# A change to a kernel

A Trainium2 kernel in Tile. Each change is traced through the code before it is run; then its result is given, and at the end why.

## The kernel

This version passes the check below. Parts that the changes do not touch are left out, as marked.

~~~python
from contextlib import ExitStack, contextmanager
import numpy as np
import concourse.bass as bass
import concourse.tile as tile
from concourse import mybir
from concourse._compat import with_exitstack
F32 = mybir.dt.float32
F16 = mybir.dt.float16
BF16 = mybir.dt.bfloat16
I32 = mybir.dt.int32
AF = mybir.ActivationFunctionType
ALU = mybir.AluOpType
AX = mybir.AxisListType
P = 128
D = 128
LN_EPS = 1e-5
BN_EPS = 1e-5
G = 8
W = 152
AHEAD = 3
BEHIND = 1
CB = 4
KG = 65
UE = 256
UT = UE // P
UG = P * G // UE
WC = 256
WOVER = 32
QB = 7
class Plan:
    def __init__(self, n_nodes: int, n_edges: int):
        self.n_nodes, self.n_edges = n_nodes, n_edges
        self.windows, u = [], 0
        while u < UG * KG:
            n = 1
            while u + n < UG * KG and self.reach(u * UE, (u + n + 1) * UE) <= WC:
                n += 1
            self.windows.append((u, n))
            u += n
    def reach(self, a: int, b: int) -> float:
        nodes = self.n_nodes * ((b / self.n_edges) ** 2 - (a / self.n_edges) ** 2)
        return nodes * (1 + 4 / (b - a) ** 0.5) + 2
    def below(self, e: int) -> int:
        q = e / self.n_edges
        return int(self.n_nodes * (q * q - 8 * q * (q * (1 - q) / self.n_edges) ** 0.5)) - 1
    def above(self, e: int) -> int:
        q = e / self.n_edges
        return int(self.n_nodes * (q * q + 8 * q * (q * (1 - q) / self.n_edges) ** 0.5)) + 2
    def unit(self, u: int) -> int:
        return min(WOVER, int(2 * np.ceil(self.reach(u * UE, (u + 1) * UE) / 2)))
    def group(self, s: int) -> int:
        b = min((s + 1) * P * G, self.n_edges)
        return min(W, int(8 * np.ceil(self.reach(s * P * G, b) / 8)))
def runs(widths):
    first = 0
    for i in range(1, len(widths) + 1):
        if i == len(widths) or widths[i] != widths[first]:
            yield first, i - first, widths[first]
            first = i
@with_exitstack
def gnn_kernel(ctx: ExitStack, tc: tile.TileContext, t: dict, out: bass.AP):
    nc = tc.nc
    x, src, dst, edge_attr = t["x"], t["src"], t["dst"], t["edge_attr_128"]
    N, E = x.shape[0], src.shape[0]
    NB = -(-N // P)
    NF = N // P
    assert N % P and E % G == 0
    GE = P * G
    NGF = E // GE
    RP = (E - NGF * GE) // G
    assert RP > 0
    NG = NGF + 1
    assert NG <= P and KG < NGF
    NCH = -(-NB // CB)
    NX = N // P
    LX = max(q for q in range(1, 7) if NX % q == 0)
    NW = -(-N // W)
    NU, NUA = KG * UG, NG * UG
    NT = KG * G
    NQ = -(-NB // QB)
    assert NB == NQ * QB
    plan = Plan(N, E)
    windows = plan.windows
    window_of = {u: c for c, (a, n) in enumerate(windows) for u in range(a, a + n)}
    pairs = [min(2, len(windows) - c) for c in range(0, len(windows), 2)]
    CODES = NB * max(plan.unit(u) for u in range(NU))
    MID = CODES // 2
    const = ctx.enter_context(tc.tile_pool(name="const", bufs=1))
    big = ctx.enter_context(tc.tile_pool(name="big", bufs=1))
    dram = ctx.enter_context(tc.tile_pool(name="dram", bufs=1, space=bass.MemoryType.DRAM))
    ps_e = ctx.enter_context(tc.tile_pool(name="ps_e", bufs=2, space=bass.MemoryType.PSUM))
    ps_c = ctx.enter_context(tc.tile_pool(name="ps_c", bufs=1, space=bass.MemoryType.PSUM))
    psum = ctx.enter_context(ExitStack())
    ps_a = psum.enter_context(tc.tile_pool(name="ps_a", bufs=3, space=bass.MemoryType.PSUM))
    ps_n = psum.enter_context(tc.tile_pool(name="ps_n", bufs=1, space=bass.MemoryType.PSUM))
    small = ctx.enter_context(tc.tile_pool(name="small", bufs=3))
    work = ctx.enter_context(tc.tile_pool(name="work", bufs=3))
    edge = ctx.enter_context(tc.tile_pool(name="edge", bufs=3))
    acc = big.tile([P, N + WC], F32)
    srcs = big.tile([P, NG * G], I32)
    dloc = big.tile([P, NG, G], F32)
    slo = big.tile([P, NT], F32)
    code = big.tile([P, NT], F32)
    brow = const.tile([1, NG], I32)
    hrow = const.tile([1, len(windows)], I32)
    urow = const.tile([1, NU], I32)
    wrow = const.tile([1, NG], I32)
    total = const.tile([1, 1], I32)
    tables = [dram.tile([N, D], F32, name=f"table{i}") for i in range(4)]
    resid = dram.tile([N, D], F32, name="resid")
    counts = [dram.tile([P, NQ, n, QB, WC], F16, name=f"counts{c}") for c, n in enumerate(pairs)]
    def chunks():
        for c in range(NCH):
            b0 = c * CB
            n0 = b0 * P
            yield c, b0, n0, min(CB * P, N - n0)
    def rows_io(eng, view, tl, b0, w, store):
        n0, nb = b0 * P, w // P
        pairs = []
        if nb:
            pairs.append((view[n0 : n0 + nb * P].rearrange("(b p) d -> p b d", p=P), tl[:, :nb, :]))
        if w % P:
            pairs.append((view[n0 + nb * P : n0 + w], tl[: w % P, nb, :]))
        for d, s in pairs:
            eng.dma_start(d, s) if store else eng.dma_start(s, d)
    def load_nodes(view, b0, w):
        xs = work.tile([P, CB, D], F32, name="xs", bufs=4)
        if w % P:
            nc.vector.memset(xs[:, w // P, :], 0.0)
        rows_io(nc.sync, view, xs, b0, w, False)
        return xs
    def by_group(pool, v, name):
        a = pool.tile([NG, GE], I32, name=name)
        m = NGF // 32 * 32
        nc.vector.memset(a[m:], -1)
        nc.sync.dma_start(a[:m], v[: m * GE].rearrange("(g e) -> g e", e=GE))
        nc.sync.dma_start(a[m:NGF], v[m * GE : NGF * GE].rearrange("(g e) -> g e", e=GE))
        nc.sync.dma_start(a[NGF:, : E - NGF * GE], v[NGF * GE :].rearrange("(o e) -> o e", o=1))
        return a
    depth = [0]
    @contextmanager
    def in_order(*more_engines):
        with ExitStack() as stack:
            if not depth[0]:
                stack.enter_context(tc.manual_schedule(engines={
                    mybir.EngineType.DVE, mybir.EngineType.PE, mybir.EngineType.Activation,
                    *more_engines}))
            depth[0] += 1
            yield
            depth[0] -= 1
# ... lines 151 to 153 left out
    pre = first.enter_context(tc.tile_pool(name="prep", bufs=1))
    def first_rows(v):
        return (v[: P * NX].rearrange("(p b) d -> p b d", p=P),
                v[P * NX :].rearrange("(p b) d -> p b d", b=1))
    x_rows, x_over = first_rows(x)
    table_rows, table_over = first_rows(tables[0])
    x_first = pre.tile([P, NX, D], F32)
    x_last = pre.tile([N - P * NX, 1, D], F32)
# ... lines 162 to 168 left out
    chunk_ends = [n0 + w for _, _, n0, w in chunks()]
    def reached(end, places, edges):
        return next((at for at in places if plan.below(at * edges) >= end), None)
    gine_ends = {e: reached(e, range(1, NG), GE) for e in chunk_ends}
# ... lines 173 to 175 left out
    diff = const.tile([P, P], I32)
    nc.gpsimd.iota(diff, pattern=[[1, P]], base=0, channel_multiplier=-1)
    ident = const.tile([P, P], F32)
    nc.vector.tensor_scalar(ident, diff, 0.0, None, op0=ALU.is_equal)
    ident16 = const.tile([P, P], F16)
    nc.vector.tensor_copy(ident16, ident)
    ident_b = const.tile([P, P], BF16)
    nc.vector.tensor_copy(ident_b, ident)
    iota = const.tile([P, W], F32)
    nc.gpsimd.iota(iota, pattern=[[1, W]], base=0, channel_multiplier=0,
                   allow_small_or_imprecise_dtypes=True)
    numbers = ps_c.tile([P, 2 * 512], F32)
    cols = numbers[:, 2 * 512 - W :]
    nc.vector.tensor_copy(cols, iota)
    more = const.tile([P, NW], F32)
    nc.gpsimd.iota(more, pattern=[[W, NW]], base=W, channel_multiplier=0,
                   allow_small_or_imprecise_dtypes=True)
    ones = const.tile([1, P], F32)
    nc.vector.memset(ones, 1.0)
    eps_ln = const.tile([P, 1], F32)
    nc.vector.memset(eps_ln, LN_EPS)
    eps_bn = const.tile([P, 1], F32)
    nc.vector.memset(eps_bn, BN_EPS)
    nc.vector.memset(acc[:, N:], 0.0)
    def bank_a():
        return ps_a.tile([P, 512], F32, name="pa")
    def bank_e():
        return ps_e.tile([P, 512], F32, name="pe")
    def bank_n():
        return ps_n.tile([P, 512], F32, name="pn")
    def norm(xs, store):
        n, nb = xs.shape[0], xs.shape[1]
        st = small.tile([P, 6, 6], F32, name="st")
        mv = small.tile([P, 6, 2], F32, name="mv")
        for j in range(nb):
            nc.vector.bn_stats(st[:n, j, :], xs[:, j, :])
        for j in range(nb):
            nc.vector.bn_aggr(mv[:n, j, :], st[:n, j, :])
        rs = small.tile([P, 2, 6], F32, name="rs")
        nc.scalar.activation(rs[:n, 0, :nb], mv[:n, :nb, 1], AF.Sqrt, bias=eps_ln[:n], scale=1.0)
        def finish():
            nc.vector.reciprocal(rs[:n, 0, :nb], rs[:n, 0, :nb])
            nc.vector.scalar_tensor_tensor(rs[:n, 1, :nb], mv[:n, :nb, 0], -1.0, rs[:n, 0, :nb],
                                           op0=ALU.mult, op1=ALU.mult)
            for j in range(nb):
                bias, scale = rs[:n, 1, j : j + 1], rs[:n, 0, j : j + 1]
                if j < (nb + 1) // 2:
                    nc.scalar.activation(xs[:, j, :], xs[:, j, :], AF.Relu, bias=bias, scale=scale)
                else:
                    nc.gpsimd.tensor_scalar(xs[:, j, :], xs[:, j, :], scale, bias, op0=ALU.mult,
                                            op1=ALU.add)
            if nb > 1:
                late = xs[:, (nb + 1) // 2 :]
                nc.gpsimd.tensor_scalar_max(late, late, 0.0)
            store()
        return finish
    def product(bank, w_t, rhs, w):
        p = bank()
        nc.tensor.matmul(p[:, :w], w_t, rhs, start=True, stop=True)
        return p[:, :w]
    def rows_of(bank, z, w):
        pt = bank().rearrange("p (b d) -> p b d", d=D)
        for j in range(-(-w // P)):
            n = min(P, w - j * P)
            nc.tensor.transpose(pt[:n, j, :], z[:, j * P : j * P + n], ident)
        return pt
    def parts_of(w):
        if w // P:
            yield P, slice(0, w // P)
        if w % P:
            yield w % P, slice(w // P, w // P + 1)
    def staged(*stages, over=None):
        with in_order():
            steps = Steps(stages)
            for chunk in list(chunks()) if over is None else over:
                steps.begin(chunk)
                steps.step()
            steps.end()
    class Steps:
        def __init__(self, stages):
            self.stages, self.under_way = stages, []
        def begin(self, chunk):
            self.under_way.append([chunk, 0, None])
        def step(self):
            for at in reversed(self.under_way):
                at[2] = self.stages[at[1]](*at[0], at[2])
                at[1] += 1
            self.under_way = [at for at in self.under_way if at[1] < len(self.stages)]
        def end(self):
            while self.under_way:
                self.step()
    cols16 = numbers[:, : 2 * 512 - W].bitcast(F16)
    assert CODES <= cols16.shape[-1]
    row = const.tile([P, 1], F32)
    nc.gpsimd.iota(row, pattern=[[0, 1]], base=-MID, channel_multiplier=1,
                   allow_small_or_imprecise_dtypes=True)
    for b in range(0, CODES, P):
        n = min(P, CODES + CODES % 2 - b)
        blk = small.tile([P, P], F16, name="blk")
        nc.vector.tensor_scalar(blk, ident, 0.0, float(b), op0=ALU.mult, op1=ALU.add)
        nc.vector.tensor_scalar(blk, blk, row, None, op0=ALU.add)
        nc.tensor.transpose(cols16[:, b : b + n], blk[:n], ident16[:n, :n])
    def transposed(f, j, step, n):
        p_t = bank_a()
        v = f[:n, j : j + (P - 1) * step + 1 : step]
        nc.tensor.transpose(p_t[:, :n], v, ident[:n, :n])
        return p_t[:, :n]
    sg = pre.tile([NG, GE], F32)
    nc.vector.tensor_copy(sg, si)
    for j in range(G):
        nc.vector.tensor_scalar_max(srcs_g[:, :, j], transposed(sg, j, G, NG), 0.0)
    def norm_first(b, got):
        if b < NX:
            xs, to = x_first[:, b : b + LX], table_rows[:, b : b + LX]
        else:
            xs, to = x_last[:], table_over
        return norm(xs, lambda: nc.sync.dma_start(to, xs))
    staged(norm_first, lambda b, finish: finish(), over=[(b,) for b in range(0, NX + 1, LX)])
    with tc.tile_pool(name="prep2", bufs=1) as pre2:
        dg = pre.tile([NG, GE], F32)
        nc.vector.tensor_copy(dg, di)
        high = pre2.tile([NG, GE], F32)
        nc.vector.tensor_scalar(high, dg, 0.0, 1.0e6, op0=ALU.is_lt, op1=ALU.mult)
        nc.vector.tensor_add(high, high, dg)
        ends = pre2.tile([NG, 3 + 2 * UG], F32)
# ... lines 301 to 305 left out
        steps = pre2.tile([NG, GE - 1], F32)
        nc.vector.tensor_tensor(steps, high[:, 1:], high[:, : GE - 1], ALU.subtract)
        nc.vector.tensor_reduce(ends[:, 2:3], steps, AX.X, ALU.min)
        span = pre2.tile([NG, 1], F32)
        nc.vector.tensor_tensor(span, ends[:, 1:2], ends[:, 0:1], ALU.subtract)
        reach = pre2.tile([NG, NW], F32)
        extra = pre2.tile([NG, 1], F32)
        nc.vector.tensor_scalar(reach, more[:NG, :], span, None, op0=ALU.is_le, op1=ALU.add,
                                accum_out=extra)
        def in_rows(cols, name):
            p_r = bank_e()
            for i, col in enumerate(cols):
                nc.tensor.matmul(p_r[:1, i * NG : (i + 1) * NG], col, ident[:NG, :NG],
                                 start=True, stop=True)
            r = pre2.tile([1, len(cols), NG], F32, name=name)
            nc.vector.tensor_copy(r.rearrange("o c g -> o (c g)"), p_r[:1, : len(cols) * NG])
            return r
# ... lines 323 to 325 left out
        lo_u = pre2.tile([1, NUA], F32)
        nc.vector.tensor_copy(lo_u.rearrange("o (g h) -> o g h", h=UG), lo_r.rearrange("o h g -> o g h"))
        hi_u = pre2.tile([1, NUA], F32)
# ... lines 329 to 332 left out
        room = pre2.tile([1, NUA], F32)
        diff_r = pre2.tile([1, NUA], F32)
        bad = pre2.tile([1, 7], F32)
        def worst(i, n):
            nc.vector.tensor_reduce(bad[:, i : i + 1], diff_r[:, :n], AX.X, ALU.max)
# ... lines 338 to 347 left out
        first_u = pre2.tile([1, NU], F32)
# ... lines 349 to 364 left out
        for i, (u, end) in enumerate(early):
# ... lines 366 to 370 left out
        some = pre2.tile([1, 1], F32)
# ... lines 372 to 375 left out
        def spread(r, n):
            p_b = bank_e()
            nc.tensor.matmul(p_b[:, :n], ones, r, start=True, stop=True)
            return p_b[:, :n]
        base_all = pre2.tile([P, NG], F32)
# ... lines 381 to 383 left out
        def by_tile(f, name):
            v = pre2.tile([P, KG, G], F32, name=name)
            for j in range(G):
                nc.vector.tensor_copy(v[:, :, j], transposed(f, j * P, 1, KG))
            return v
        s_t = by_tile(sg, "s_t").rearrange("p g j -> p (g j)")
        d_t = by_tile(dg, "d_t")
        block_i = pre2.tile([P, NT], I32)
        nc.vector.tensor_copy(block_i, s_t)
        nc.vector.tensor_scalar(block_i, block_i, 7, None, op0=ALU.arith_shift_right)
        block = pre2.tile([P, NT], F32)
# ... lines 395 to 407 left out
    vrows = const.tile([12, D], F32)
    at, r = {}, 0
# ... lines 410 to 413 left out
        at[name] = r
# ... lines 415 to 417 left out
    vcols = const.tile([P, 12], F32)
    nc.vector.tensor_copy(vcols, p_v[:, :12])
    def vec(name, layer=0):
        return vcols[:, at[name] + layer : at[name] + layer + 1]
    w0 = {}
    for name in ("L0_gnn_W1", "L0_gnn_W2"):
        w0[name] = const.tile([D, 2, D], F32, name=name)
        nc.sync.dma_start(w0[name], t[name].rearrange("l i o -> i l o"))
    w1 = {}
    for name in ("w1a", "w1b", "w2a", "w2b"):
        raw = small.tile([D, D], F32, name="wraw")
# ... lines 429 to 431 left out
        w1[name] = const.tile([D, D], F32, name=name)
        nc.vector.tensor_copy(w1[name], p_w[:, :D])
    own = {}
    for name in ("eps1", "eps2"):
        e = t["L1_gnn_" + name]
        own[name] = const.tile([P, 1], F32, name=name)
        nc.sync.dma_start(own[name], bass.AP(tensor=e.tensor, offset=e.offset, ap=[[0, P], [1, 1]]))
        nc.vector.tensor_scalar_add(own[name], own[name], 1.0)
    setup.close()
    full = edge_attr[: NGF * GE].rearrange("(g p j) d -> g p (j d)", p=P, j=G)
    rest = edge_attr[NGF * GE :].rearrange("(p j) d -> p (j d)", j=G)
    def load_rows(pool, g, n):
        rows = pool.tile([P, G, D], F32, name="rows", bufs=AHEAD + 2)
        to = rows.rearrange("p g d -> p (g d)")
        if n < P:
            nc.sync.dma_start(to[:n], rest)
        elif isinstance(g, int):
            nc.sync.dma_start(to, full[g])
        else:
            nc.sync.dma_start(to, full[bass.ds(g, 1)].rearrange("o p f -> (o p) f"))
        return rows
    def gather(table, n, idx):
        g = edge.tile([P, G, D], F32, name="g", bufs=8)
        for j in range(G):
            nc.gpsimd.indirect_dma_start(
                out=g[:n, j, :], out_offset=None, in_=table,
                in_offset=bass.IndirectOffsetOnAxis(ap=idx[:n, j : j + 1], axis=0))
        return g
    def places(dl, w):
        onehot = edge.tile([P, G, W], F32, name="onehot")[:, :, :w]
        nc.vector.tensor_tensor(onehot, cols[:, None, :w].to_broadcast([P, G, w]),
                                dl[:, :, None].to_broadcast([P, G, w]), ALU.is_equal)
        return onehot
    def sums(g, n, onehot, rows):
        if rows is not None:
            nc.vector.tensor_add(g[:n], g[:n], rows[:n])
            nc.scalar.activation(g[:n], g[:n], AF.Relu)
        pe = bank_e()[:, : onehot.shape[-1]]
        for j in range(G):
            nc.tensor.matmul(pe, g[:n, j, :], onehot[:n, j, :], start=j == 0, stop=j == G - 1)
        return pe
    class Places:
        def __init__(self, row, most):
            self.row, self.most, self.got = row, most, {}
        def ready(self, s):
            if s not in self.got:
                e = min(s + 8, self.row.shape[-1])
                _, got = nc.values_load_multi_w_load_instructions(
                    self.row[0:1, s:e], engines=[mybir.EngineType.DVE], min_val=0, max_val=self.most)
                self.got = dict(zip(range(s, e), got))
        def at(self, s, w):
            self.ready(s)
            return bass.ds(self.got[s], w)
    class Columns(Places):
        def __init__(self, bases):
            super().__init__(bases, N)
            self.late = []
        def add(self, s, sums):
            a = acc[:, self.at(s, sums.shape[-1])]
            nc.vector.tensor_add(a, a, sums)
        def later(self, s, sums, behind):
            self.late.append((s, sums))
            while len(self.late) > behind:
                self.add(*self.late.pop(0))
    class Counter:
        def __init__(self, pool, zero):
            self.pool, self.zero = pool, zero
            self.at = Places(urow, WC - 1)
            self.wins, self.late, self.chores = {}, [], []
            for c in range(2):
                self.clear(c)
            while self.chores:
                self.chores.pop(0)()
        def clear(self, c):
            if c < len(windows):
                win = self.wins[c] = self.pool.tile([P, NB, WC + WOVER], F16, name="win", bufs=2)
                flat = win.rearrange("p b w -> p (b w)").bitcast(F32)
                n = flat.shape[-1] // NQ
                for q in range(NQ):
                    self.chores.append(lambda v=flat[:, q * n : (q + 1) * n], n=n: nc.scalar.copy(
                        v, self.zero.to_broadcast([P, n])))
        def store(self, c):
            to = counts[c // 2][:, :, c % 2]
            v = self.wins[c].rearrange("p (q b) w -> p q b w", b=QB)[:, :, :, :WC]
            for q in range(NQ):
                self.chores.append(lambda q=q: nc.sync.dma_start(to[:, q], v[:, q]))
        def flush(self):
            while self.late:
                u, b, n, w, pa = self.late.pop(0)
                v = self.wins[window_of[u]][:, b : b + n, self.at.at(u, w)]
                nc.vector.tensor_add(v, v, pa[:, : n * w].rearrange("p (b w) -> p b w", w=w))
        def count(self, u):
            w = plan.unit(u)
            width = NB * w
            los, ats = [], []
            for j in range(UT):
                col = u * UT + j
                lo_j = self.pool.tile([P, P], F16, name="lo_j", bufs=2 * UT)
                nc.vector.tensor_scalar(lo_j, cols16[:, MID : MID + P], slo[:, col : col + 1], None,
                                        op0=ALU.is_equal)
                at_j = self.pool.tile([P, CODES], F16, name="at_j", bufs=2 * UT)
                nc.vector.tensor_scalar(at_j[:, :width], cols16[:, :width], code[:, col : col + 1],
                                        None, op0=ALU.is_equal)
                los.append(lo_j)
                ats.append(at_j)
            self.at.ready(max(u - 1, 0))
            self.flush()
            most = 512 // w
            per = -(-NB // -(-NB // most))
            for b in range(0, NB, per):
                n = min(per, NB - b)
                pa = bank_a()
                for j in range(UT):
                    nc.tensor.matmul(pa[:, : n * w], los[j], ats[j][:, b * w : (b + n) * w],
                                     start=j == 0, stop=j == UT - 1)
                self.late.append((u, b, n, w, pa))
            c = window_of[u]
            a, n = windows[c]
            if u == a and c:
                self.store(c - 1)
            if u == a + n // 2 and c:
                self.clear(c + 1)
            for _ in range(2 if u + 1 < a + n else len(self.chores)):
                if self.chores:
                    self.chores.pop(0)()
        def end(self):
            self.flush()
            self.store(len(windows) - 1)
            while self.chores:
                self.chores.pop(0)()
    def begin(table):
        for c, b0, n0, w in chunks():
            h = load_nodes(table, b0, w)
            pt = bank_a()
            for j in range(-(-w // P)):
                nc.tensor.transpose(pt[:, j * P : (j + 1) * P], h[:, j, :], ident)
            nc.scalar.copy(acc[:, n0 : n0 + w], pt[:, :w])
    def split(table, xp):
        def high(c, b0, n0, w, got):
            h = load_nodes(table, b0, w)
            b = slice(b0, b0 - (-w // P))
            nc.scalar.copy(xp[0][:, b], h[:, : -(-w // P)])
            return h[:, : -(-w // P)], b
        def middle(c, b0, n0, w, got):
            h, b = got
            nc.vector.tensor_tensor(h, h, xp[0][:, b], ALU.subtract)
            nc.scalar.copy(xp[1][:, b], h)
            return got
        def low(c, b0, n0, w, got):
            h, b = got
            nc.vector.tensor_tensor(xp[2][:, b], h, xp[1][:, b], ALU.subtract)
        staged(high, middle, low)
    def begin_of_parts(c, b0, n0, w, xp, scale):
        pt = bank_e()
        for j in range(-(-w // P)):
            for i in range(3):
                nc.tensor.matmul(pt[:, j * P : (j + 1) * P], xp[i][:, b0 + j, :], ident_b,
                                 start=i == 0, stop=i == 2)
        nc.scalar.activation(acc[:, n0 : n0 + w], pt[:, :w], AF.Copy, scale=scale)
    def gine_edges(pool, l, counter, nodes):
        table = tables[l]
        with in_order():
            if l == 0:
                begin(table)
            rows = {}
            steps, rest = Steps(nodes), list(chunks())
            cs = Columns(brow)
            half = min((a for a, _ in windows), key=lambda a: abs(2 * a - NU))
            first, last = (0, half) if l == 0 else (half, NU)
            u = first
            for s in range(NG):
                n = P if s < NGF else RP
                for r in range(s if s else 0, min(s + AHEAD + 1, NG)):
                    if r not in rows:
                        rows[r] = load_rows(pool, r, P if r < NGF else RP)
                g = gather(table, n, srcs[:, s * G : (s + 1) * G])
                onehot = places(dloc[:, s, :], plan.group(s))
                while u < last and (u - first) * (NG - 2) < (s + 1) * (last - first):
                    counter.count(u)
                    u += 1
                cs.ready(max(s - BEHIND, 0))
                cs.later(s, sums(g, n, onehot, rows.pop(s)), BEHIND)
                rows[s] = None
                steps.step()
                ready = gine_ends[rest[0][2] + rest[0][3]]
                if ready is not None and ready <= s + 1 - BEHIND:
                    steps.begin(rest.pop(0))
            counter.flush()
            while cs.late:
                cs.add(*cs.late.pop(0))
            for chunk in rest:
                steps.begin(chunk)
                steps.step()
            steps.end()
            if l:
                counter.end()
        anew(table, None, pool, nodes)
    def gin_edges(pool, l, nodes):
        table = tables[2 + l]
        xp = [pool.tile([P, NB, D], BF16, name=f"xp{i}") for i in range(3)]
        split(table, xp)
        with in_order():
            steps, rest = Steps(nodes), list(chunks())
            cs, ch = Columns(brow), Columns(hrow)
            pieces = [(c, q) for c in range(len(pairs)) for q in range(NQ)]
            own_terms = list(chunks()) if l == 0 else []
            done = 0
            def begin_nodes(s):
                c = done // NQ
                u = windows[2 * c][0] if c < len(pairs) else NU
                for chunk in list(rest):
                    end = chunk[2] + chunk[3]
                    counted, gathered = counted_ends[end], gine_ends[end]
                    by_counts = counted is not None and u >= counted
                    by_groups = gathered is not None and s >= gathered and (
                        u == NU or chunk[2] >= gathered_from)
# ... lines 648 to 652 left out
            def piece(c, q):
                nonlocal pa
                n = pairs[c]
                piece_t = pool.tile([P, QB * 2 * WC], F16, name="piece", bufs=5)
                flat = piece_t[:, : n * QB * WC]
                nc.sync.dma_start(flat, counts[c][:, q].rearrange("p n b w -> p (n b w)"))
                v = flat.rearrange("p (n b w) -> p n b w", b=QB, w=WC)
                if q == 0:
                    pa = bank_a()[:, : n * WC].rearrange("p (n w) -> p n w", w=WC)
                if q == NQ - 1:
                    ch.ready(2 * c)
                for b in range(QB):
                    for i in range(3):
                        nc.tensor.matmul(pa, xp[i][:, q * QB + b, :], v[:, :, b, :],
                                         start=q + b + i == 0,
                                         stop=q == NQ - 1 and b == QB - 1 and i == 2)
                if q == NQ - 1:
                    for k in range(n):
                        ch.add(2 * c + k, pa[:, k, :])
            def pieces_to(n):
                nonlocal done
                while done < min(n, len(pieces)):
                    piece(*pieces[done])
                    done += 1
                    for _ in range(5):
                        if own_terms:
                            begin_of_parts(*own_terms.pop(0), xp, own[f"eps{l + 1}"])
            for s in range(KG, NG):
                n = P if s < NGF else RP
                g = gather(table, n, srcs[:, s * G : (s + 1) * G])
                onehot = places(dloc[:, s, :], plan.group(s))
                pieces_to(max(3, -(-(s - KG + 1) * len(pieces) // (NG - KG - 1))))
                cs.ready(max(s - BEHIND, KG))
                cs.later(s, sums(g, n, onehot, None), BEHIND)
                steps.step()
                begin_nodes(s + 1 - BEHIND)
            while cs.late:
                cs.add(*cs.late.pop(0))
            for chunk in rest:
                steps.begin(chunk)
                steps.step()
            steps.end()
        anew(table, own[f"eps{l + 1}"], None, nodes)
    def anew(table, scale, pool, nodes):
        def own_term(rows, n, n0):
            h = work.tile([P, CB, D], F32, name="xs", bufs=4)
            nc.sync.dma_start(h[:n, 0, :], rows)
            pt = bank_a()
            nc.tensor.transpose(pt[:, :n], h[:n, 0, :], ident[:n, :n])
            to = acc[:, n0 : n0 + n] if isinstance(n0, int) else acc[:, bass.ds(n0, n)]
            nc.scalar.activation(to, pt[:, :n], AF.Copy, scale=1.0 if scale is None else scale)
        def of_windows(g, n):
            col = g * G
            idx = small.tile([P, G], I32, name="idx")
            dl = small.tile([P, G], F32, name="dl")
            if isinstance(g, int):
                nc.vector.tensor_copy(idx, srcs[:, col : col + G])
                nc.vector.tensor_scalar_add(dl, dloc[:, g, :], float(W))
                at_g = slice(g, g + 1)
            else:
                nc.vector.tensor_copy(idx, srcs[:, bass.ds(col, G)])
                nc.vector.tensor_scalar_add(
                    dl, dloc.rearrange("p g j -> p (g j)")[:, bass.ds(col, G)], float(W))
                at_g = bass.ds(g, 1)
            k = nc.values_load(wrow[0:1, at_g], min_val=1, max_val=NW)
            b = nc.values_load(brow[0:1, at_g], engines=[mybir.EngineType.DVE],
                               min_val=0, max_val=N)
            with tc.For_i(0, k) as i:
                nc.vector.tensor_scalar_add(dl, dl, -float(W))
                g_t = gather(table, n, idx)
                pe = sums(g_t, n, places(dl, W), load_rows(pool, g, n) if pool is not None else None)
                at_c = nc.s_assert_within(b + i * W, min_val=0, max_val=N)
                a = acc[:, bass.ds(at_c, W)]
                nc.vector.tensor_add(a, a, pe)
        with tc.If(nc.values_load(total[0:1, 0:1], min_val=0, max_val=1) > 0):
            with tc.For_i(0, NF) as b:
                own_term(table[bass.ds(b * P, P), :], P, b * P)
            own_term(table[NF * P :, :], N - NF * P, NF * P)
            with tc.For_i(0, NGF) as g:
                of_windows(g, P)
            of_windows(NGF, RP)
            staged(*nodes)
    def batch_norm(l):
        st = small.tile([P, NCH, 6], F32, name="bst")
        def first(c, b0, n0, w, got):
            p = product(bank_n, w0["L0_gnn_W1"][:, l, :], acc[:, n0 : n0 + w], w)
            nc.vector.bn_stats(st[:, c, :], p)
            nc.scalar.copy(acc[:, n0 : n0 + w], p)
        def end():
            mv = small.tile([P, 2], F32, name="bmv")
            nc.vector.bn_aggr(mv, st.rearrange("p c s -> p (c s)"))
            bn = small.tile([P, 5], F32, name="bn")
            nc.scalar.activation(bn[:, 0:1], mv[:, 1:2], AF.Sqrt, bias=eps_bn, scale=1.0)
            nc.vector.reciprocal(bn[:, 1:2], bn[:, 0:1])
            nc.vector.tensor_mul(bn[:, 2:3], bn[:, 1:2], vec("L0_gnn_gamma", l))
            nc.vector.tensor_add(bn[:, 3:4], mv[:, 0:1], vec("L0_gnn_b1", l))
            nc.vector.tensor_tensor(bn[:, 3:4], vec("L0_gnn_b1", l), bn[:, 3:4], ALU.subtract)
            nc.vector.tensor_mul(bn[:, 4:5], bn[:, 3:4], bn[:, 2:3])
            nc.vector.tensor_add(bn[:, 4:5], bn[:, 4:5], vec("L0_gnn_beta", l))
            return bn[:, 2:3], bn[:, 4:5]
        return (first,), end
    def store_rows(table, pt, b0, w):
        h = work.tile([P, CB, D], F32, name="h")
        for n, b in parts_of(w):
            nc.vector.tensor_copy(h[:n, b, :], pt[:n, b, :])
        rows_io(nc.sync, table, h, b0, w, True)
    def add_rows(xs, pt, w):
        for n, b in parts_of(w):
            nc.vector.tensor_add(xs[:n, b, :], xs[:n, b, :], pt[:n, b, :])
    def gine_nodes(l, scale, bias):
        def scaled(c, b0, n0, w, got):
            y = work.tile([P, CB * P], F32, name="y", bufs=2)
            nc.scalar.activation(y[:, :w], acc[:, n0 : n0 + w], AF.Relu, bias=bias, scale=scale)
            return y
        def second(c, b0, n0, w, y):
            p = product(bank_e, w0["L0_gnn_W2"][:, l, :], y[:, :w], w)
            z = acc[:, n0 : n0 + w] if l == 0 else work.tile([P, CB * P], F32, name="z", bufs=2)[:, :w]
            nc.scalar.activation(z, p, AF.Relu, bias=vec("L0_gnn_b2", l))
            return z
        def rows(c, b0, n0, w, z):
            return rows_of(bank_a, z, w)
        def residual(c, b0, n0, w, pt):
            xs = load_nodes(x, b0, w)
            add_rows(xs, pt, w)
            rows_io(nc.sync, resid, xs, b0, w, True)
            return norm(xs[:, : -(-w // P)],
                        lambda: rows_io(nc.sync, tables[2], xs, b0, w, True))
        if l == 0:
            staged(scaled, second, rows,
                   lambda c, b0, n0, w, pt: store_rows(tables[1], pt, b0, w))
        else:
            staged(scaled, second, rows, residual, lambda c, b0, n0, w, finish: finish())
    with tc.tile_pool(name="gine", bufs=1) as gine:
        zero = gine.tile([P, 1], F32)
        nc.vector.memset(zero, 0.0)
        counter = Counter(gine, zero)
        for l in range(2):
            stages, end = batch_norm(l)
            gine_edges(gine, l, counter, stages)
            gine_nodes(l, *end())
    psum.close()
    ps_a = psum.enter_context(tc.tile_pool(name="ps_p", bufs=2, space=bass.MemoryType.PSUM))
    ps_n = psum.enter_context(tc.tile_pool(name="ps_m", bufs=2, space=bass.MemoryType.PSUM))
    def gin_nodes(l):
        k = str(l + 1)
        def hidden(c, b0, n0, w, got):
            p = product(bank_n, w1[f"w{k}a"], acc[:, n0 : n0 + w], w)
            y = work.tile([P, CB * P], F32, name="y", bufs=2)
            nc.scalar.activation(y[:, :w], p, AF.Relu, bias=vec(f"L1_gnn_b{k}a"))
            return y
        def second(c, b0, n0, w, y):
            p = product(bank_n, w1[f"w{k}b"], y[:, :w], w)
            z = work.tile([P, CB * P], F32, name="z", bufs=2)[:, :w]
            nc.scalar.activation(z, p, AF.Identity if l else AF.Relu, bias=vec(f"L1_gnn_b{k}b"))
            if l == 0:
                nc.scalar.activation(acc[:, n0 : n0 + w], z, AF.Copy, scale=own["eps2"])
            return z
        def table_3(c, b0, n0, w, z):
            store_rows(tables[3], rows_of(bank_n, z, w), b0, w)
        def result(c, b0, n0, w, z):
            xs = load_nodes(resid, b0, w)
            add_rows(xs, rows_of(bank_n, z, w), w)
            rows_io(nc.sync, out, xs, b0, w, True)
        return hidden, second, (result if l else table_3)
    with tc.tile_pool(name="gin", bufs=1) as gin:
        for l in range(2):
            gin_edges(gin, l, gin_nodes(l))
_INS = ["x", "src", "dst", "edge_attr_128",
        "L0_gnn_W1", "L0_gnn_b1", "L0_gnn_gamma", "L0_gnn_beta", "L0_gnn_W2", "L0_gnn_b2",
        "L1_gnn_w1a", "L1_gnn_b1a", "L1_gnn_w1b", "L1_gnn_b1b", "L1_gnn_eps1",
        "L1_gnn_w2a", "L1_gnn_b2a", "L1_gnn_w2b", "L1_gnn_b2b", "L1_gnn_eps2"]
def kernel(**inputs):
    import concourse.bacc as bacc
    from concourse.bass_utils import run_bass_kernel_spmd
    nc = bacc.Bacc("TRN2", target_bir_lowering=False, num_devices=1)
    arrays, args = {}, {}
    for name in _INS:
        a = np.asarray(inputs[name])
        a = np.ascontiguousarray(a.reshape(1) if a.ndim == 0 else a)
        arrays[f"in_{name}"] = a
        args[name] = nc.dram_tensor(f"in_{name}", a.shape, mybir.dt.from_np(a.dtype),
                                    kind="ExternalInput").ap()
    out = nc.dram_tensor("out", arrays["in_x"].shape, F32, kind="ExternalOutput").ap()
# ... lines 836 to 840 left out
~~~

## The check

Each version is built for the chip and then run in the instruction-level simulator with its race detector on. The run must end, and the outputs must be finite and agree with the reference within bounds. A version can fail by a data race, a semaphore race, a deadlock, NaN or inf, wrong values, a read of memory that it has not written, or a refusal by the build. The simulator fills memory that was never written with NaN and refuses most reads of bytes that still belong to an earlier tile. Tile gives a tile its slot at its first write; tiles of one tag take their slots in the order in which the code first writes them, while other ready work may be reordered; a deadlock over slots is found when the kernel is built. The race detector takes semaphore waits and drains, with what follows from them, as order. Queue order serves between TensorE's matmuls and transposes, except in the row-tile case below; on another engine it does not order a compute instruction's write after an earlier compute instruction's read, whatever the distance. It also counts as data races, when nothing orders them, two engines on one PSUM bank and 32-partition quadrant, reads included; two matmuls from different row tiles of one tiling mode into one bank and quadrant; and two Pool instructions in which different Q7 cores both read or both write the same 16 partitions, the cores being counted from each operand's start partition. A wait on an engine's compute instruction covers its earlier compute instructions. Most reads of SBUF or PSUM bytes last written under another tensor's name are refused, padding included.

## Change 1, to the kernel above

~~~diff
--- before.py
+++ after.py
@@ -20,12 +20,12 @@
 AHEAD = 3
 BEHIND = 1
 CB = 4
-KG = 65
+KG = 70
 UE = 256
 UT = UE // P
 UG = P * G // UE
 WC = 256
-WOVER = 32
+WOVER = 30
 QB = 7
 class Plan:
     def __init__(self, n_nodes: int, n_edges: int):
@@ -95,7 +95,6 @@
     ps_n = psum.enter_context(tc.tile_pool(name="ps_n", bufs=1, space=bass.MemoryType.PSUM))
     small = ctx.enter_context(tc.tile_pool(name="small", bufs=3))
     work = ctx.enter_context(tc.tile_pool(name="work", bufs=3))
-    edge = ctx.enter_context(tc.tile_pool(name="edge", bufs=3))
     acc = big.tile([P, N + WC], F32)
     srcs = big.tile([P, NG * G], I32)
     dloc = big.tile([P, NG, G], F32)
@@ -106,7 +105,8 @@
     urow = const.tile([1, NU], I32)
     wrow = const.tile([1, NG], I32)
     total = const.tile([1, 1], I32)
-    tables = [dram.tile([N, D], F32, name=f"table{i}") for i in range(4)]
+    tables = [dram.tile([N, D], F32, name=f"table{i}") for i in range(3)]
+    tables.append(dram.tile([N, 3 * D], BF16, name="table3"))
     resid = dram.tile([N, D], F32, name="resid")
     counts = [dram.tile([P, NQ, n, QB, WC], F16, name=f"counts{c}") for c, n in enumerate(pairs)]
     def chunks():
@@ -123,8 +123,8 @@
             pairs.append((view[n0 + nb * P : n0 + w], tl[: w % P, nb, :]))
         for d, s in pairs:
             eng.dma_start(d, s) if store else eng.dma_start(s, d)
-    def load_nodes(view, b0, w):
-        xs = work.tile([P, CB, D], F32, name="xs", bufs=4)
+    def load_nodes(pool, view, b0, w):
+        xs = pool.tile([P, CB, D], F32, name="xs", bufs=4 if pool is work else 8)
         if w % P:
             nc.vector.memset(xs[:, w // P, :], 0.0)
         rows_io(nc.sync, view, xs, b0, w, False)
@@ -450,15 +450,21 @@
         else:
             nc.sync.dma_start(to, full[bass.ds(g, 1)].rearrange("o p f -> (o p) f"))
         return rows
-    def gather(table, n, idx):
-        g = edge.tile([P, G, D], F32, name="g", bufs=8)
+    def in_parts(table):
+        return table.shape[-1] == 3 * D
+    def gather(pool, table, n, idx):
+        if in_parts(table):
+            g = pool.tile([P, G, 3 * D], BF16, name="g", bufs=5)
+        else:
+            g = pool.tile([P, G, D], F32, name="g", bufs=8 if pool is edge else 6)
         for j in range(G):
             nc.gpsimd.indirect_dma_start(
                 out=g[:n, j, :], out_offset=None, in_=table,
                 in_offset=bass.IndirectOffsetOnAxis(ap=idx[:n, j : j + 1], axis=0))
         return g
-    def places(dl, w):
-        onehot = edge.tile([P, G, W], F32, name="onehot")[:, :, :w]
+    def places(pool, table, dl, w):
+        onehot = pool.tile([P, G, W], BF16 if in_parts(table) else F32, name="onehot",
+                           bufs=3)[:, :, :w]
         nc.vector.tensor_tensor(onehot, cols[:, None, :w].to_broadcast([P, G, w]),
                                 dl[:, :, None].to_broadcast([P, G, w]), ALU.is_equal)
         return onehot
@@ -467,8 +473,10 @@
             nc.vector.tensor_add(g[:n], g[:n], rows[:n])
             nc.scalar.activation(g[:n], g[:n], AF.Relu)
         pe = bank_e()[:, : onehot.shape[-1]]
-        for j in range(G):
-            nc.tensor.matmul(pe, g[:n, j, :], onehot[:n, j, :], start=j == 0, stop=j == G - 1)
+        terms = [(j, f) for j in range(G) for f in range(0, g.shape[-1], D)]
+        for j, f in terms:
+            nc.tensor.matmul(pe, g[:n, j, f : f + D], onehot[:n, j, :], start=(j, f) == terms[0],
+                             stop=(j, f) == terms[-1])
         return pe
     class Places:
         def __init__(self, row, most):
@@ -561,33 +569,39 @@
                 self.chores.pop(0)()
     def begin(table):
         for c, b0, n0, w in chunks():
-            h = load_nodes(table, b0, w)
+            h = load_nodes(work, table, b0, w)
             pt = bank_a()
             for j in range(-(-w // P)):
                 nc.tensor.transpose(pt[:, j * P : (j + 1) * P], h[:, j, :], ident)
             nc.scalar.copy(acc[:, n0 : n0 + w], pt[:, :w])
     def split(table, xp):
+        def part(b, i):
+            return xp[:, b, i * D : (i + 1) * D]
         def high(c, b0, n0, w, got):
-            h = load_nodes(table, b0, w)
+            h = load_nodes(work, table, b0, w)[:, : -(-w // P)]
             b = slice(b0, b0 - (-w // P))
-            nc.scalar.copy(xp[0][:, b], h[:, : -(-w // P)])
-            return h[:, : -(-w // P)], b
+            nc.scalar.copy(part(b, 0), h)
+            return h, b
         def middle(c, b0, n0, w, got):
             h, b = got
-            nc.vector.tensor_tensor(h, h, xp[0][:, b], ALU.subtract)
-            nc.scalar.copy(xp[1][:, b], h)
+            nc.vector.tensor_tensor(h, h, part(b, 0), ALU.subtract)
+            nc.scalar.copy(part(b, 1), h)
             return got
         def low(c, b0, n0, w, got):
             h, b = got
-            nc.vector.tensor_tensor(xp[2][:, b], h, xp[1][:, b], ALU.subtract)
+            nc.vector.tensor_tensor(part(b, 2), h, part(b, 1), ALU.subtract)
         staged(high, middle, low)
-    def begin_of_parts(c, b0, n0, w, xp, scale):
+    def load_parts(table, xp):
+        nc.vector.memset(xp[:, NB - 1], 0.0)
+        for c, b0, n0, w in chunks():
+            rows_io(nc.sync, table, xp[:, b0 : b0 - (-w // P)], b0, w, False)
+    def of_parts(xp, b, nb, scale, to):
         pt = bank_e()
-        for j in range(-(-w // P)):
+        for j in range(nb):
             for i in range(3):
-                nc.tensor.matmul(pt[:, j * P : (j + 1) * P], xp[i][:, b0 + j, :], ident_b,
-                                 start=i == 0, stop=i == 2)
-        nc.scalar.activation(acc[:, n0 : n0 + w], pt[:, :w], AF.Copy, scale=scale)
+                nc.tensor.matmul(pt[:, j * P : (j + 1) * P], xp[:, b + j, i * D : (i + 1) * D],
+                                 ident_b, start=i == 0, stop=i == 2)
+        nc.scalar.activation(to, pt[:, : to.shape[-1]], AF.Copy, scale=scale)
     def gine_edges(pool, l, counter, nodes):
         table = tables[l]
         with in_order():
@@ -604,8 +618,8 @@
                 for r in range(s if s else 0, min(s + AHEAD + 1, NG)):
                     if r not in rows:
                         rows[r] = load_rows(pool, r, P if r < NGF else RP)
-                g = gather(table, n, srcs[:, s * G : (s + 1) * G])
-                onehot = places(dloc[:, s, :], plan.group(s))
+                g = gather(edge, table, n, srcs[:, s * G : (s + 1) * G])
+                onehot = places(edge, table, dloc[:, s, :], plan.group(s))
                 while u < last and (u - first) * (NG - 2) < (s + 1) * (last - first):
                     counter.count(u)
                     u += 1
@@ -625,11 +639,11 @@
             steps.end()
             if l:
                 counter.end()
-        anew(table, None, pool, nodes)
+        anew(edge, table, None, pool, nodes)
     def gin_edges(pool, l, nodes):
         table = tables[2 + l]
-        xp = [pool.tile([P, NB, D], BF16, name=f"xp{i}") for i in range(3)]
-        split(table, xp)
+        xp = pool.tile([P, NB, 3 * D], BF16, name="xp")
+        (load_parts if in_parts(table) else split)(table, xp)
         with in_order():
             steps, rest = Steps(nodes), list(chunks())
             cs, ch = Columns(brow), Columns(hrow)
@@ -663,7 +677,7 @@
                     ch.ready(2 * c)
                 for b in range(QB):
                     for i in range(3):
-                        nc.tensor.matmul(pa, xp[i][:, q * QB + b, :], v[:, :, b, :],
+                        nc.tensor.matmul(pa, xp[:, q * QB + b, i * D : (i + 1) * D], v[:, :, b, :],
                                          start=q + b + i == 0,
                                          stop=q == NQ - 1 and b == QB - 1 and i == 2)
                 if q == NQ - 1:
@@ -676,11 +690,12 @@
                     done += 1
                     for _ in range(5):
                         if own_terms:
-                            begin_of_parts(*own_terms.pop(0), xp, own[f"eps{l + 1}"])
+                            _, b0, n0, w = own_terms.pop(0)
+                            of_parts(xp, b0, -(-w // P), own[f"eps{l + 1}"], acc[:, n0 : n0 + w])
             for s in range(KG, NG):
                 n = P if s < NGF else RP
-                g = gather(table, n, srcs[:, s * G : (s + 1) * G])
-                onehot = places(dloc[:, s, :], plan.group(s))
+                g = gather(pool, table, n, srcs[:, s * G : (s + 1) * G])
+                onehot = places(pool, table, dloc[:, s, :], plan.group(s))
                 pieces_to(max(3, -(-(s - KG + 1) * len(pieces) // (NG - KG - 1))))
                 cs.ready(max(s - BEHIND, KG))
                 cs.later(s, sums(g, n, onehot, None), BEHIND)
@@ -692,14 +707,20 @@
                 steps.begin(chunk)
                 steps.step()
             steps.end()
-        anew(table, own[f"eps{l + 1}"], None, nodes)
-    def anew(table, scale, pool, nodes):
+        anew(pool, table, own[f"eps{l + 1}"], None, nodes)
+    def anew(pool, table, scale, edge_rows, nodes):
         def own_term(rows, n, n0):
+            to = acc[:, n0 : n0 + n] if isinstance(n0, int) else acc[:, bass.ds(n0, n)]
+            if in_parts(table):
+                h = work.tile([P, CB, 3 * D], BF16, name="h16", bufs=2)
+                nc.vector.memset(h[:, 0, :], 0.0)
+                nc.sync.dma_start(h[:n, 0, :], rows)
+                of_parts(h, 0, 1, scale, to)
+                return
             h = work.tile([P, CB, D], F32, name="xs", bufs=4)
             nc.sync.dma_start(h[:n, 0, :], rows)
             pt = bank_a()
             nc.tensor.transpose(pt[:, :n], h[:n, 0, :], ident[:n, :n])
-            to = acc[:, n0 : n0 + n] if isinstance(n0, int) else acc[:, bass.ds(n0, n)]
             nc.scalar.activation(to, pt[:, :n], AF.Copy, scale=1.0 if scale is None else scale)
         def of_windows(g, n):
             col = g * G
@@ -719,8 +740,9 @@
                                min_val=0, max_val=N)
             with tc.For_i(0, k) as i:
                 nc.vector.tensor_scalar_add(dl, dl, -float(W))
-                g_t = gather(table, n, idx)
-                pe = sums(g_t, n, places(dl, W), load_rows(pool, g, n) if pool is not None else None)
+                g_t = gather(pool, table, n, idx)
+                rows = load_rows(edge_rows, g, n) if edge_rows is not None else None
+                pe = sums(g_t, n, places(pool, table, dl, W), rows)
                 at_c = nc.s_assert_within(b + i * W, min_val=0, max_val=N)
                 a = acc[:, bass.ds(at_c, W)]
                 nc.vector.tensor_add(a, a, pe)
@@ -759,20 +781,22 @@
     def add_rows(xs, pt, w):
         for n, b in parts_of(w):
             nc.vector.tensor_add(xs[:n, b, :], xs[:n, b, :], pt[:n, b, :])
-    def gine_nodes(l, scale, bias):
+    def gine_nodes(l, pool, scale, bias):
         def scaled(c, b0, n0, w, got):
             y = work.tile([P, CB * P], F32, name="y", bufs=2)
             nc.scalar.activation(y[:, :w], acc[:, n0 : n0 + w], AF.Relu, bias=bias, scale=scale)
             return y
         def second(c, b0, n0, w, y):
             p = product(bank_e, w0["L0_gnn_W2"][:, l, :], y[:, :w], w)
-            z = acc[:, n0 : n0 + w] if l == 0 else work.tile([P, CB * P], F32, name="z", bufs=2)[:, :w]
+            z = acc[:, n0 : n0 + w]
+            if l:
+                z = work.tile([P, CB * P], F32, name="z", bufs=2)[:, :w]
             nc.scalar.activation(z, p, AF.Relu, bias=vec("L0_gnn_b2", l))
             return z
         def rows(c, b0, n0, w, z):
             return rows_of(bank_a, z, w)
         def residual(c, b0, n0, w, pt):
-            xs = load_nodes(x, b0, w)
+            xs = loaded.pop(c)
             add_rows(xs, pt, w)
             rows_io(nc.sync, resid, xs, b0, w, True)
             return norm(xs[:, : -(-w // P)],
@@ -781,15 +805,26 @@
             staged(scaled, second, rows,
                    lambda c, b0, n0, w, pt: store_rows(tables[1], pt, b0, w))
         else:
-            staged(scaled, second, rows, residual, lambda c, b0, n0, w, finish: finish())
-    with tc.tile_pool(name="gine", bufs=1) as gine:
+            loaded, ahead = {}, list(chunks())
+            def load(c, b0, n0, w, got):
+                while ahead and len(loaded) < 6:
+                    k, b, _, n = ahead.pop(0)
+                    loaded[k] = load_nodes(pool, x, b, n)
+                return scaled(c, b0, n0, w, got)
+            staged(load, second, rows, residual, lambda c, b0, n0, w, finish: finish())
+    with tc.tile_pool(name="edge", bufs=1) as edge, tc.tile_pool(name="gine", bufs=1) as gine:
         zero = gine.tile([P, 1], F32)
         nc.vector.memset(zero, 0.0)
         counter = Counter(gine, zero)
         for l in range(2):
             stages, end = batch_norm(l)
             gine_edges(gine, l, counter, stages)
-            gine_nodes(l, *end())
+            if l == 0:
+                with in_order():
+                    gine_nodes(l, None, *end())
+    residuals = ctx.enter_context(tc.tile_pool(name="residuals", bufs=1))
+    with in_order():
+        gine_nodes(1, residuals, *end())
     psum.close()
     ps_a = psum.enter_context(tc.tile_pool(name="ps_p", bufs=2, space=bass.MemoryType.PSUM))
     ps_n = psum.enter_context(tc.tile_pool(name="ps_m", bufs=2, space=bass.MemoryType.PSUM))
@@ -807,15 +842,28 @@
             if l == 0:
                 nc.scalar.activation(acc[:, n0 : n0 + w], z, AF.Copy, scale=own["eps2"])
             return z
-        def table_3(c, b0, n0, w, z):
-            store_rows(tables[3], rows_of(bank_n, z, w), b0, w)
+        def high_part(c, b0, n0, w, z):
+            pt = rows_of(bank_n, z, w)
+            h = work.tile([P, CB, D], F32, name="h")
+            h16 = work.tile([P, CB, 3 * D], BF16, name="h16", bufs=2)
+            for n, b in parts_of(w):
+                nc.scalar.copy(h16[:n, b, :D], pt[:n, b, :])
+                nc.vector.tensor_tensor(h[:n, b, :], pt[:n, b, :], h16[:n, b, :D], ALU.subtract)
+            return h, h16
+        def other_parts(c, b0, n0, w, got):
+            h, h16 = got
+            for n, b in parts_of(w):
+                nc.scalar.copy(h16[:n, b, D : 2 * D], h[:n, b, :])
+                nc.vector.tensor_tensor(h16[:n, b, 2 * D :], h[:n, b, :], h16[:n, b, D : 2 * D],
+                                        ALU.subtract)
+            rows_io(nc.sync, tables[3], h16, b0, w, True)
         def result(c, b0, n0, w, z):
-            xs = load_nodes(resid, b0, w)
+            xs = load_nodes(residuals, resid, b0, w)
             add_rows(xs, rows_of(bank_n, z, w), w)
             rows_io(nc.sync, out, xs, b0, w, True)
-        return hidden, second, (result if l else table_3)
-    with tc.tile_pool(name="gin", bufs=1) as gin:
-        for l in range(2):
+        return (hidden, second, result) if l else (hidden, second, high_part, other_parts)
+    for l in range(2):
+        with tc.tile_pool(name=f"gin{l}", bufs=1) as gin:
             gin_edges(gin, l, gin_nodes(l))
 _INS = ["x", "src", "dst", "edge_attr_128",
         "L0_gnn_W1", "L0_gnn_b1", "L0_gnn_gamma", "L0_gnn_beta", "L0_gnn_W2", "L0_gnn_b2",
~~~

### Trace

1. Hunks in diff order.
 - Constants: `KG` 65→70 (`NT`, `NU`, windows, `counts`), `WOVER` 32→30 (`win` width, unit cap).
 - `edge` pool leaves `ctx`. `tables[3]` becomes `[N, 384]` BF16.
 - `load_nodes` takes a pool, with 4 or 8 `xs` slots.
 - `gather`, `places` and `sums` take a pool and a BF16 three-part form.
 - `split`, `load_parts`, `of_parts`: one `xp` tile `[P, NB, 384]`.
 - `anew`: new `h16` in `work`.
 - `gine_nodes`: preloaded residual rows. Layer 1 moves after `gine` closes, with a pool `residuals`.
 - `gin_nodes`: stages `high_part` and `other_parts`, with `h16` in `work`. A separate pool per `gin` layer.

2. Sizes. N and E are not printed. `NB == NQ * QB` makes NB a multiple of 7. `CODES <= cols16.shape[-1]` is NB·unit ≤ 1744. `st` is sized for six blocks and `LX` divides NX, so NX = 48, NB = 49 fits well; NX = 41 would give LX = 1. `W = 152` fits a last-group reach of about 146 at N/E = 1/16. Working numbers: N about 6250, E about 100000, NG = 98, NCH = 13. These are inferences.

3. Does `WOVER = 30` break the count windows? At u = 279, reach is about 6250·2·0.7155·0.00256·1.25 + 2 ≈ 30.6, so 32 is capped to 30. The mean span is 23, so 30 still has ample room. CODES = 1470, MID = 735, both exact in F16. `most` = 17, per = 17, and 17·30 = 510 ≤ 512. The offset limit 255 + 30 = 285 fits 286. `flat` has 49·143 = 7007 words, and 7007/7 = 1001, so the clears cover the tile. The check on `bad` is partly left out.

4. Window schedule. Store of c-1 is queued at `u == a`, after `self.flush()`. Clear of c+1 is queued later in the same list, and the last unit drains `len(self.chores)`. Slot order is therefore store, then clear, with two `win` slots. A last single window gives n = 1 in `piece`, which slices `piece_t[:, : n * QB * WC]`. It closes.

5. `split`: `part(b, 0)` writes `xp[:, b, 0:128]`, with `h` now sliced to the chunk's blocks. The last chunk is b0 = 48, w = 106, and `memset(xs[:, 0, :])` covers its 22 unused partitions. `load_parts` does `memset(xp[:, NB - 1], 0.0)` and then writes 106 rows of block 48 by DMA. The memset is the first writer of the rest. `xp[:, q * QB + b, ...]` never meets NaN.

6. `high_part`: `nc.scalar.copy(h16[:n, b, :D], pt...)`, then a subtraction with one PSUM and one SBUF input. The Trainium skill allows one PSUM tensor input on VectorE. The ScalarE and VectorE reads of one bank must not overlap; the subtraction also reads `h16`, which the copy writes, so the same block is ordered. Were a chunk to have two parts, the second part's copy against the first part's subtraction would be a same-bank pair that Tile orders. `other_parts` writes 128:256 and 256:384 before the store. Every column of the n rows is written.

7. Slots of `h16` (2). `Steps.step` walks newest first, so `high_part` of chunk k+1 precedes `other_parts` of chunk k: two live, two slots. Chunk k+2 comes a step later, when chunk k's `other_parts` is already issued. `h` has three. If `begin_nodes` starts several chunks together, `y` with two slots would already bind; those lines are partly left out. No cycle follows from the printed lines.

8. `sums` with parts: 24 terms, `start` on (0,0), `stop` on (7,256), one group in one bank. BF16 one-hot values are exact, and both operands are BF16. The three parts keep about 24 bits. `of_parts` in `own_term` has nb = 1 and `to` of n columns, after `memset(h[:, 0, :], 0.0)`. Values are sound.

9. Residual preload. The first `load` issues chunks 0 to 5. `residual` of 0 pops at step 3, chunk 6 loads at step 4, and chunk 8 loads at step 6. Chunk 0's `finish` ran at step 4, so slot 0 of eight is released by instructions issued earlier. Chunk 12 loads at step 10, after `finish` of 4 at step 8. No deadlock. `loaded.pop(c)` always finds its key.

10. Lifetimes: `edge` and `gine` close before `residuals` opens, and later `gather` calls use the gin pool. `pool is edge` still has a bound name. The `end` used afterwards is layer 1's, with `bst` in `small`. Nothing stale.

11. Space, since `h16` is new in `work`, a pool open throughout. Bytes per partition, padded to 32.
 - const: rows 416+64+1120+416+32; diff, ident 1024; ident16, ident_b 512; iota 608; more 192; ones 512; eps and row 96; vrows 512; vcols 64; w0 2048; w1 2048; own 64. Sum 9728.
 - big: acc 26048, srcs 3136, dloc 3136, slo 2240, code 2240. Sum 36800.
 - small: 3·(160+64+64+256+512+32+32+320+32+32) = 4512.
 - work: xs 8192, y 4096, z 4096, h 6144, h16 2·3072 = 6144. Sum 28672.

12. In the gine phase: edge is g 8·4096 = 32768 and onehot 3·4864 = 14592, sum 47360. gine is zero 32, rows 5·4096 = 20480, win 2·28032 = 56064, lo_j 1024, at_j 4·2944 = 11776, sum 89376. Total: 9728 + 36800 + 4512 + 28672 + 47360 + 89376 = 216448. The Trainium skill's SBUF page gives 224 KiB less 16 KiB of DMA scratch, about 208 KiB, or 212992. That is over by 3456.

13. Does the same sum admit the earlier version? Remove h16 (6144), add 384 for `win`, take off about 400 for slo, code and rows: about 210290. It fits with 2.7 KB left, so the sum is consistent. Moving `edge` beside `gine` saves nothing in this phase, because both are open together.

14. Could N and E rescue it? NB = 49 bounds N to 6145 and up, saving about 420 in acc. The smallest NG of 72 saves under 2000. Both together stay above the limit. Only NB = 42 or a smaller multiple of 7 would fit. A tag is sized to the maximum of all its tiles, so `work` should carry `h16` from the start; if its bytes were taken only after `gine` closes, the phase would fit.

15. Other phases: gin0 is 79712 + 16384 + xp 37632 + piece 35840 + g 24576 + onehot 14592 = 208736, which fits. gin1 is 79712 + 16384 + 37632 + 35840 + 30720 + 7296 = 207584, which fits.

16. Weighing. Dataflow, slots and ordering of the new stages close in steps 5 to 9. The one fault found is the gine-phase total, raised by `h16` in the long-lived `work`. It would be met at build, before any run. It rests on inferred sizes and on how `work` is reserved, so the forecast of a refusal for lack of space is moderate.

Verdict before the run: the build refuses it (chance of passing: 42 in 100).

### Result

The version was refused by the build.

~~~text
ValueError: Not enough space for pool "gine" with 87.28125 kb per partition, max_allocated=0 in MemoryType.SB. There was 83.75 kb per partition left
  Pool allocated at kernel.py:815
  line 885, in kernel: gnn_kernel(tc, args, out)
~~~

## Trying a fix

Steps 11 and 12 found this. Pool "gine" asks 87.28125 kb, step 12's 89376 bytes, against 83.75 kb left, so 3616 bytes are missing. `h16` reserves 6144 in `work`; only the gin layers use it, so the repair moves both uses to their pools.

~~~diff
--- before.py
+++ after.py
@@ -713,5 +713,5 @@
             to = acc[:, n0 : n0 + n] if isinstance(n0, int) else acc[:, bass.ds(n0, n)]
             if in_parts(table):
-                h = work.tile([P, CB, 3 * D], BF16, name="h16", bufs=2)
+                h = pool.tile([P, CB, 3 * D], BF16, name="h16", bufs=2)
                 nc.vector.memset(h[:, 0, :], 0.0)
                 nc.sync.dma_start(h[:n, 0, :], rows)
@@ -846,5 +846,5 @@
             pt = rows_of(bank_n, z, w)
             h = work.tile([P, CB, D], F32, name="h")
-            h16 = work.tile([P, CB, 3 * D], BF16, name="h16", bufs=2)
+            h16 = gin.tile([P, CB, 3 * D], BF16, name="h16", bufs=2)
             for n, b in parts_of(w):
                 nc.scalar.copy(h16[:n, b, :D], pt[:n, b, :])
~~~

Without `h16` in `work`, 89.75 kb should remain for "gine", which asks 87.28125. Each gin layer carries the same 6144 bytes as before, now in its own pool: by step 15 the totals are 208736 and 207584, below the roughly 212832 that the message implies. Slot counts do not change, and `gin` is bound before `high_part` runs. The new risk is a second fault that the early refusal hid, in the deferred layer or the BF16 parts. Chance of passing: 82 in 100.

The patched version deadlocked.

~~~text
DeadlockException: Deadlock detected!
Tile xs_26077 (needed by I-26078, InstDMACopy from kernel.py::125) is waiting for a slot of tag 'xs' (without tag= or offset=, a tile's tag is its name) of pool 'residuals' (bufs=8); all of that tag's slots are held by xs_24247, xs_24572, xs_24682, xs_25055, xs_25220, xs_25520, xs_25630, xs_25990.
Tile h16_22436 (needed by I-22437, InstTensorCopy from kernel.py::850) is waiting for a slot of tag 'h16' (without tag= or offset=, a tile's tag is its name) of pool 'gin0' (bufs=2); all of that tag's slots are held by h16_22413, h16_22427.
If the tiles on a line above must be live at the same time, raise bufs= for their tag or give some of them another tag.
  line 884, in kernel: with tile.TileContext(nc) as tc:
~~~

### A second try, on top of the first

The space fault is gone; a deadlock that it hid now shows. Tag `h16` in 'gin0' has two slots, held by h16_22413 and h16_22427, while h16_22436 waits at line 850. `Steps.step` runs newest first, so when two chunks reach `high_part` in one step after another chunk reached it a step earlier, both copies into `h16` precede the earlier chunk's `other_parts` on ScalarE. `in_order` keeps that order, so its slot cannot be freed. Step 7 allowed only one chunk per step; the id gaps suggest the tail, where `begin_nodes` and `for chunk in rest` likely share a step. The change's `bufs=2` set this off. Three slots are needed, as `h` has. The waiting 'residuals' loads are likely prefetch for `result`, stalled behind this; `own_term` keeps two.

~~~diff
--- before.py
+++ after.py
@@ -846,5 +846,5 @@
             pt = rows_of(bank_n, z, w)
             h = work.tile([P, CB, D], F32, name="h")
-            h16 = gin.tile([P, CB, 3 * D], BF16, name="h16", bufs=2)
+            h16 = gin.tile([P, CB, 3 * D], BF16, name="h16", bufs=3)
             for n, b in parts_of(w):
                 nc.scalar.copy(h16[:n, b, :D], pt[:n, b, :])
~~~

With three slots both chunks of one step get theirs, and `other_parts` of the earlier chunk then runs. A later `high_part` comes after that release in issue order. The third slot adds 3072 bytes: 211808 in gin0 against about 212832, so roughly 1024 remain. Three chunks in one step behind another would still block, `h` included, but the id gaps point to the last chunks. A fault in the BF16 values or in `residuals` could still show. Chance of passing: 80 in 100.

The patched version passed the check.

The pass confirms both repairs together: the bytes leave `work`, and three `h16` slots end the deadlock. The patch cures the fault for the check; it was not run on a chip. Its price is 3,072 more bytes in `gin0`. That chunks share a step in the tail is inferred, since part of `begin_nodes` is left out; that three slots are enough is shown by the pass for these sizes alone. The `residuals` line went away with no change to that pool, so it followed from the stall on `h16`. "Step 7 allowed only one chunk per step" is false: that step raised "several chunks together".

## Why change 1 failed

Two rules decide the case. A pool is charged for every tag it holds for as long as it is open, whichever phase uses the tag. Change 1 put `h16` into `work`, which is open through the whole kernel. Before it, `work` had no such tag and the gine phase fitted.

The refusal hid a second fault. Where an engine's order is fixed, a tag needs a slot for the tile about to be written and one for every earlier tile whose release waits for work that the engine does after that write. ScalarE first writes `h16` in `high_part` and writes its second part in `other_parts`, so in its fixed order a third first write blocked the very work that would free a slot.

Before the change the stage here was `table_3`, with no `h16`. `y`, with two slots too, is written on ScalarE but read by a TensorE matmul in `second`, which can go on while ScalarE waits.

On a chip. The build refuses this version, so no program exists and nothing reaches a chip.

The trace in hindsight. Steps 11 and 12 decided the refusal, and their bytes for `gine` are exact. Step 12's "over by 3456" is wrong: 89,376 − 85,760 = 3,616. With 16 KiB of DMA scratch taken off, the space left before `gine` is 160 bytes less than its sum gives. Step 13's remainder, resting on the same sum, shrinks from about 2,704 to about 2,544 bytes if those 160 bytes were there before as well; its finding stands.

Step 7 missed the second fault. Its two live tiles hold for one chunk per step. Its fallback, that `y` "would already bind", fails: TensorE frees `y`, while `h16` waits on ScalarE's own later work. Step 16 therefore wrongly says that the slots of the new stages close in steps 5 to 9.

Step 1 is wrong on one point: `sums` takes no pool; only `gather` and `places` gain that argument. This has no bearing on either fault.

The first message settles step 14's doubt about when `work` is charged, and the match in `gine` supports NB = 49, which step 2 inferred. Step 15's totals still rested on inferred sizes; the patched version fits with one more `h16` slot in `gin0`.

To carry over. When a change adds a tile tag to a pool that stays open over several phases, add the bytes of its slots to the fullest of them, even if the tile is used only in another. Where the code can start several chunks in one step, count the tag's live tiles for that case, in the fixed order of the engine that writes them and whose later work their release waits for.
